# Moving the first hidden group of batch 0 ahead of the batch 2 scores on the tensor, scalar and vector engines

A Trainium2 kernel in raw Bass, reviewed for correctness before it was run.

## The reference

~~~python
import numpy as np
import jax
import jax.numpy as jnp
def _softmax(x, axis=-1):
    return jax.nn.softmax(x, axis=axis)
def _gelu(x):
    return jax.nn.gelu(x, approximate=True)
def _silu(x):
    return jax.nn.silu(x)
def _sigmoid(x):
    return jax.nn.sigmoid(x)
def _layernorm(x, axis=-1, eps=1e-05):
    m = jnp.mean(x, axis=axis, keepdims=True)
    v = jnp.var(x, axis=axis, keepdims=True)
    return (x - m) / jnp.sqrt(v + eps)
def _scatter_add(tgt, idx, src, axis=0):
    return tgt.at[idx].add(src)
def _segment_sum(src, seg, n):
    return jax.ops.segment_sum(src, seg, n)
kernel_name = 'mk_xattn_ffn_d1_seqx_r4_86066b'
def setup_inputs(seed: int=0):
    np.random.seed(seed)
    _w = jnp.asarray
    def _rec_inputs():
        import jax
        import jax.numpy as jnp
        _rk = jax.random.key(seed)
        x = 7.22e-05 + 1 * jax.random.normal(jax.random.fold_in(_rk, 1), (4, 512, 512), jnp.float32)
        _lenS = 512 - jax.random.randint(jax.random.fold_in(_rk, 7), (4,), 0, max(1, 512 // 4) + 1, jnp.int32)
        _lenS2 = 512 - jax.random.randint(jax.random.fold_in(_rk, 8), (4,), 0, max(1, 512 // 4) + 1, jnp.int32)
        _ctx_1024P = jax.random.normal(jax.random.fold_in(_rk, 11), (4, 16, 256), jnp.float32)
        _ctx_1024c = jax.random.dirichlet(jax.random.fold_in(_rk, 511), 0.3 * jnp.ones((16,), jnp.float32), (4, 512))
        _ctx_1024t = jnp.einsum('bsk,bkd->bsd', _ctx_1024c, _ctx_1024P)
        _ctx_1024t = _ctx_1024t * jax.lax.rsqrt(jnp.mean(jnp.square(_ctx_1024t)) + 1e-12) * 0.953939
        ctx_1024 = 2.81802e-05 + 1.00001 * (_ctx_1024t + 0.3 * jax.random.normal(jax.random.fold_in(_rk, 611), (4, 512, 256), jnp.float32))
        return (x, ctx_1024)
    x, ctx_1024 = _rec_inputs()
    def _L0_xattn_setup():
        import jax, jax.numpy as jnp
        import numpy as np
        key = jax.random.key(seed)
        ks = jax.random.split(key, 6)
        B, L, N, C, D = (8, 128, 512, 256, 128)
        return {'teacher_logits': jax.random.normal(ks[0], (B, L, N), dtype=jnp.float32), 'teacher_features': jax.random.normal(ks[1], (B, N, C), dtype=jnp.float32), 'Wq': jax.random.normal(ks[2], (D, C), dtype=jnp.float32) * (1.0 / np.sqrt(C)), 'bq': jnp.zeros((D,), dtype=jnp.float32), 'Wk': jax.random.normal(ks[3], (D, C), dtype=jnp.float32) * (1.0 / np.sqrt(C)), 'bk': jnp.zeros((D,), dtype=jnp.float32)}
    _L0_xattn_all = _L0_xattn_setup()
    _L0_xattn_in = {k: v for k, v in _L0_xattn_all.items() if k in ('Wq', 'bq', 'Wk', 'bk')}
    del _L0_xattn_all
    def _L0_ffn_setup():
        import jax, jax.numpy as jnp
        import numpy as np
        EPS = 1e-08
        def _bit_quant(w):
            scale = jnp.maximum(jnp.mean(jnp.abs(w)), EPS)
            w_ternary = jnp.clip(jnp.round(w / scale), -1.0, 1.0)
            return w + jax.lax.stop_gradient(w_ternary - w)
        key = jax.random.key(seed)
        k = jax.random.split(key, 5)
        emb, dff = (512, 2048)
        B, S = (4, 512)
        x = jax.random.normal(k[0], (B, S, emb), dtype=jnp.float32)
        w1 = jax.random.normal(k[1], (dff, emb), dtype=jnp.float32) * 0.02
        b1 = jax.random.normal(k[2], (dff,), dtype=jnp.float32) * 0.02
        w2 = jax.random.normal(k[3], (emb, dff), dtype=jnp.float32) * 0.02
        b2 = jax.random.normal(k[4], (emb,), dtype=jnp.float32) * 0.02
        return {'x': x, 'w1': w1, 'b1': b1, 'w2': w2, 'b2': b2}
    _L0_ffn_all = _L0_ffn_setup()
    _L0_ffn_in = {k: v for k, v in _L0_ffn_all.items() if k in ('w1', 'b1', 'w2', 'b2')}
    del _L0_ffn_all
    return {'x': x, 'ctx_1024': ctx_1024, 'L0_xattn_Wq': _L0_xattn_in['Wq'], 'L0_xattn_bq': _L0_xattn_in['bq'], 'L0_xattn_Wk': _L0_xattn_in['Wk'], 'L0_xattn_bk': _L0_xattn_in['bk'], 'L0_ffn_w1': _L0_ffn_in['w1'], 'L0_ffn_b1': _L0_ffn_in['b1'], 'L0_ffn_w2': _L0_ffn_in['w2'], 'L0_ffn_b2': _L0_ffn_in['b2']}
def reference(x, ctx_1024, L0_xattn_Wq, L0_xattn_bq, L0_xattn_Wk, L0_xattn_bk, L0_ffn_w1, L0_ffn_b1, L0_ffn_w2, L0_ffn_b2):
    import jax
    import jax.numpy as jnp
    def _L0_xattn_ref(teacher_logits, teacher_features, Wq, bq, Wk, bk):
        import jax, jax.numpy as jnp
        import numpy as np
        query = jnp.einsum('bnc,dc->bnd', teacher_features, Wq) + bq
        key = jnp.einsum('bnc,dc->bnd', teacher_features, Wk) + bk
        energy = jnp.einsum('bnd,bmd->bnm', query, key)
        attention = jax.nn.softmax(energy, axis=-1)
        x_m = jnp.einsum('bln,bmn->blm', teacher_logits, attention)
        return x_m
    def _L0_ffn_ref(x, w1, b1, w2, b2):
        import jax, jax.numpy as jnp
        import numpy as np
        EPS = 1e-08
        def _bit_quant(w):
            scale = jnp.maximum(jnp.mean(jnp.abs(w)), EPS)
            w_ternary = jnp.clip(jnp.round(w / scale), -1.0, 1.0)
            return w + jax.lax.stop_gradient(w_ternary - w)
        w1q = _bit_quant(w1)
        w2q = _bit_quant(w2)
        h = jnp.einsum('bsd,fd->bsf', x, w1q) + b1
        h = jax.nn.gelu(h, approximate=False)
        return jnp.einsum('bsf,df->bsd', h, w2q) + b2
    x = x + _L0_xattn_ref(_layernorm(x, axis=-1), ctx_1024, L0_xattn_Wq, L0_xattn_bq, L0_xattn_Wk, L0_xattn_bk)
    x = x + _L0_ffn_ref(_layernorm(x, axis=-1), L0_ffn_w1, L0_ffn_b1, L0_ffn_w2, L0_ffn_b2)
    return x
_drawn_inputs = setup_inputs
def setup_inputs(seed=0):
    import zlib
    import numpy as np
    out = dict(_drawn_inputs(seed))
    spreads = {'L0_xattn_bq': (0.0, 0.1), 'L0_xattn_bk': (0.0, 2.0)}
    factors = {'L0_ffn_b1': 57.884, 'L0_ffn_b2': 64.0}
    for name, (base, spread) in spreads.items():
        noise = np.random.default_rng([zlib.crc32(name.encode()), seed]).standard_normal(out[name].shape)
        drawn = base * np.exp(spread * noise) if base else spread * noise
        out[name] = jnp.asarray(drawn.astype(out[name].dtype))
    for name, factor in factors.items():
        out[name] = (out[name] * factor).astype(out[name].dtype)
    return out
~~~

## The kernel before

This version passed the check below.

Parts that the change does not touch are left out, as marked.

~~~python
from contextlib import ExitStack
import concourse.bass as bass
from concourse import mybir
from concourse.alu_op_type import AluOpType as ALU
ACT = mybir.ActivationFunctionType
AX = mybir.AxisListType
F32 = mybir.dt.float32
F16 = mybir.dt.float16
F32R = mybir.dt.float32r
U8 = mybir.dt.uint8
I32 = mybir.dt.int32
LN_SCALE = 2.0 ** 10
PROB_SCALE = 2.0 ** 15
HIDDEN_TOP = 2.0 ** 14
LN_EPS = 1e-5
QUANT_EPS = 1e-8
WARM_UP = 10
ROUND = 1.5 * 2.0 ** 23
UPPER_BITS = -(1 << 12)
def xattn_ffn(nc, x, ctx_in, Wq, bq, Wk, bk, w1, b1, w2, b2, out):
    B, L, D = x.shape
    C = ctx_in.shape[2]
    H = Wq.shape[0]
    F = w1.shape[0]
    P = 128
    NT = L // P
    NC = C // P
    ND = D // P
    NF = F // P
    Q = 4
    R = P // Q
    NCH = 8
    WN = F * D // P
    CH = WN // NCH
    GROUPS = NF // 4
    EARLY = 2
    LAST = B - 1
    B1, W1, W2 = 0, 1, 2
    assert ctx_in.shape[1] == L and D == L and H == P and D == ND * P and B == 4
    with ExitStack() as stack:
        def sb(name, shape, dt=F32):
            return stack.enter_context(nc.sbuf_tensor(name, shape, dt))
        def sem(name):
            return stack.enter_context(nc.semaphore(name))
# ... lines 45 to 61 left out
        WT = sb("WT", [P, 2, NC, H])
# ... lines 63 to 96 left out
        ST = 2 * NT * D
# ... lines 98 to 101 left out
        N_TERNARY = 4
# ... lines 103 to 126 left out
        ps_t = [stack.enter_context(nc.psum_tensor(f"ps_t{i}", [P, L], F32)) for i in range(4)]
        ps_e = [stack.enter_context(nc.psum_tensor(f"ps_e{i}", [P, L], F32)) for i in range(4)]
# ... lines 129 to 163 left out
        stats2_done, mv2_done = sem("stats2_done"), sem("mv2_done")
        max_done, inv_done, x2_done, y_done = sem("max_done"), sem("inv_done"), sem("x2_done"), sem("y_done")
        b1_total_read = sem("b1_total_read")
        abs_row_done, total_read, inv_scale_done = sem("abs_row_done"), sem("total_read"), sem("inv_scale_done")
        tern_done = sem("tern_done")
        bound_step, h_scale_done = sem("bound_step"), sem("h_scale_done")
        x2_lo_done, xn_lo_done, probs_lo_done = sem("x2_lo_done"), sem("xn_lo_done"), sem("probs_lo_done")
        bank_read = [sem(f"bank_read{j}") for j in range(4)]
        N_PROBS0, N_PROBS1 = 0, 1
        def n_hidden(b, g):
            return 2 + GROUPS * b + g
        def qk_bank(b, s):
            if b == 0:
# ... lines 177 to 189 left out
        HALVES = (slice(0, D // 2), slice(D // 2, D))
        LAST_BANKS = (ps_e[3], ps_e[0])
# ... lines 192 to 397 left out
        def _(pe):
# ... lines 399 to 422 left out
            PARTS = ((0, 0), (0, 1), (1, 0))
# ... lines 424 to 433 left out
            def scores_by_parts(tiles, free):
                pe.wait_ge(qk_upper_done, 1)
                pe.wait_ge(qk_lower_done, 1)
                for t in tiles:
# ... lines 438 to 441 left out
                    mm.then_inc(scores_ready, 1)
            def scores(b, tiles, free):
                pe.wait_ge(qkT_done, 2 * b + 3 if b else 2)
                for t in tiles:
# ... lines 446 to 469 left out
            def attend(b, free, tiles):
                for t in tiles:
# ... lines 472 to 474 left out
                            if t == 0 and b < EARLY:
                                if n == 0 and j == 0 and b == 0:
                                    pe.wait_ge(xnT_hi_done, ND)
                                if b == 1 and j == 0 and n < 2:
                                    pe.wait_ge(xn1T_here[n], 16)
                                if n == 0:
                                    pe.wait_ge(probsT_hi_done, NT * b + j + 1)
                                if n == 1 and b == 0:
                                    pe.wait_ge(xn0_read, j + 1)
                                if n == 2:
                                    pe.wait_ge(bank_read[j], (N_PROBS1 if b else N_PROBS0) + 1)
                            if t == 0 and b >= EARLY and n == 0 and j == 0:
                                pe.wait_ge(xnT_here[b - EARLY], 32)
                                pe.wait_ge(probsT_here[b - EARLY], 32)
                            mm = nc.tensor.matmul(attn_bank(b, t)[:], xnT(b)[:, u, j, t * P:(t + 1) * P],
                                                  probsT(b)[:, v, j], start=(n == 0 and j == 0),
                                                  stop=(n == 2 and j == NT - 1))
                    mm.then_inc(attn_ready, 1)
            def hidden(b, g):
                if g == 0:
                    pe.wait_ge(x2T_here[b], 32 if b else 64)
                for t in range(4):
                    if b == 0 and t % 2 == 0:
                        pe.wait_ge(w1T_here[2 * g + t // 2], 16)
                    if b == 0 and g == 0 and t == 2:
                        pe.wait_ge(total_read, W1)
                        total(W2, ps_t[3])
                        pe.wait_ge(b1_total_read, 1)
                    if b == 0 and g == 0 and t == 3:
                        pe.wait_ge(total_read, W2)
                    pe.wait_ge(bank_read[t], n_hidden(b, g))
                    k = g * 4 + t
                    for v in range(2):
                        for j in range(ND):
                            mm = nc.tensor.matmul(ps_t[t][:], w1T[:, k, j], x2T[:, b % 2, v, :, j],
                                                  start=(v == 0 and j == 0), stop=(v == 1 and j == ND - 1))
                    mm.then_inc(hidden_ready, 1)
            def first_output():
                for k in range(NF):
                    if k % 2 == 0:
                        pe.wait_ge(w2T_here[k // 2], 16)
                    pe.wait_ge(bank_read[k % 4], n_hidden(0, k // 4) + 1)
                    for t in range(NT):
                        if k == 0:
                            pe.wait_ge(exp_done, NT * EARLY + t + 1)
                        for part in (gT_hi, gT_lo):
                            mm = nc.tensor.matmul(y_bank(0, t)[:], part[:, k, t * P:(t + 1) * P], w2T[:, k],
                                                  start=(k == 0 and part is gT_hi), stop=(k == NF - 1 and part is gT_lo))
                        if k == NF - 1:
                            mm.then_inc(y_ready, 1)
            def output(b, t):
                pe.wait_ge(y_done, NT * b + t - 1)
                for k in range(NF):
                    if t == 0:
                        pe.wait_ge(bank_read[k % 4], n_hidden(b, k // 4) + 1)
                    for part in (gT_hi, gT_lo):
                        mm = nc.tensor.matmul(y_bank(b, t)[:], part[:, k, t * P:(t + 1) * P], w2T[:, k],
                                              start=(k == 0 and part is gT_hi), stop=(k == NF - 1 and part is gT_lo))
                mm.then_inc(y_ready, 1)
            def last_output(half, columns):
                for k in range(NF):
                    for part in (gT_hi, gT_lo):
                        mm = nc.tensor.matmul(LAST_BANKS[half][:, columns], part[:, k, (NT - 1) * P:NT * P],
                                              w2T[:, k, columns], start=(k == 0 and part is gT_hi),
                                              stop=(k == NF - 1 and part is gT_lo))
                mm.then_inc(y_ready, 1)
            pe.wait_ge(zeros_done, 1)
            for _ in range(WARM_UP):
                nc.tensor.matmul(ps_e[0][:], gT_lo[:, 0, 0:P], gT_lo[:, 0], start=True, stop=True)
            pe.wait_ge(ident_done, 1)
            pe.wait_ge(W_here, 16 * 2)
            for s in range(2):
                for k in range(NC):
                    mm = nc.tensor.transpose(ps_e[2][:, (2 * s + k) * P:(2 * s + k + 1) * P],
                                             W_columns[:, s, k], ident[:])
            mm.then_inc(WT_ready, 1)
            first_projection()
            pe.wait_ge(b1_here, 16)
            nc.tensor.transpose(ps_e[3][:, 0:NF], b1_rows[:], ident[0:NF, 0:NF]).then_inc(b1T_ready, 1)
            def free(t):
                if t == 1:
                    pe.wait_ge(qkT_done, 3)
                if t == 3:
                    pe.wait_ge(b1_col_done, 1)
            scores(0, range(NT), free)
            project(1, lambda k: None)
            turn_first_xn()
            turn_probs(0)
            scores(1, range(NT), lambda t: pe.wait_ge(xn0_read, t + 1))
            attend(0, lambda t: pe.wait_ge(exp_done, NT + t + 1), [0, 1, 2])
            turn_probs(1)
            attend(0, lambda t: pe.wait_ge(exp_done, NT + t + 1), [3])
            attend(1, lambda t: pe.wait_ge(x2_done, t + 1), [0, 1])
            pe.wait_ge(bank_read[2], N_PROBS1 + 1)
            total(B1, ps_t[2])
            pe.wait_ge(bank_read[3], N_PROBS1 + 1)
            total(W1, ps_t[3])
            attend(1, lambda t: pe.wait_ge(x2_done, t + 1), [2])
            project(2, lambda s: pe.wait_ge(bank_read[s], N_PROBS1 + 1))
            attend(1, lambda t: pe.wait_ge(x2_done, t + 1), [3])
            scores(2, range(NT), lambda t: pe.wait_ge(x2_done, NT + t + 1))
            def scores_free(b):
                def free(t):
                    if t >= 2:
                        pe.wait_ge(exp_done, NT * b + t - 1)
                return free
            def attend_free(b):
                def free(t):
                    if b == EARLY and t < 2:
                        pe.wait_ge(y_done, t + 1)
                    elif t < 2:
                        pe.wait_ge(exp_done, NT * b + t + 3)
                    else:
                        pe.wait_ge(x2_done, NT * b + t - 1)
                return free
            for g in range(GROUPS):
                hidden(0, g)
            first_output()
            for b in (1, 2):
                a = b + 1
                hidden(b, 0)
                attend(a, attend_free(a), [0])
                hidden(b, 1)
                attend(a, attend_free(a), [1])
                hidden(b, 2)
                attend(a, attend_free(a), [2, 3])
                hidden(b, 3)
                if b == 1:
                    project_by_parts(lambda s: pe.wait_ge(x2_done, NT * 2 + s + 3))
                    output(b, 0)
                    scores_by_parts((0, 1), scores_free(3))
                    output(b, 1)
                    scores_by_parts((2, 3), scores_free(3))
                    output(b, 2)
                    output(b, 3)
                else:
                    for t in range(NT):
                        output(b, t)
            for g in range(GROUPS):
                hidden(LAST, g)
            for t in range(NT - 1):
                output(LAST, t)
            for half, columns in enumerate(HALVES):
                if half == 0:
                    pe.wait_ge(y_done, NT * LAST + 2)
                else:
                    pe.wait_ge(x2_done, NT * B)
                last_output(half, columns)
        @block.scalar
        def _(act):
            def copy_first_qk():
                for s, columns, n in ((1, slice(0, L), 1), (0, slice(0, P), 2), (0, slice(P, L), 2)):
                    act.wait_ge(qk_ready, n)
                    nc.scalar.activation(qkT[:, s, columns], qk_bank(0, s)[:, columns], ACT.Identity,
                                         bias=bqk[:, s:s + 1]).then_inc(qkT_done, 1)
            def copy_qk(b):
                for s in range(2):
                    act.wait_ge(qk_ready, 2 * b + s + 1)
                    nc.scalar.activation(qkT[:, s], qk_bank(b, s)[:], ACT.Identity,
                                         bias=bqk[:, s:s + 1]).then_inc(qkT_done, 1)
            def exps(b, tiles=range(NT)):
                for t in tiles:
                    act.wait_ge(max_done, NT * b + t + 1)
                    nc.scalar.activation(probs[:, t], scores_bank(b, t)[:], ACT.Exp, bias=row_max[:, t:t + 1],
                                         accum_out=row_sum[:, t:t + 1]).then_inc(exp_done, 1)
            def high_turned_probs(b):
                for j in range(NT):
                    act.wait_ge(probsT_ready, NT * b + j + 1)
                    nc.scalar.copy(probsT(b)[:, 0, j], ps_t[j][:]).then_inc(probsT_hi_done, 1)
            def high_turned_xn():
                for j in range(ND):
                    act.wait_ge(xnT_ready, j + 1)
                    nc.scalar.copy(xnT(0)[:, 0, j], ps_e[j][:]).then_inc(xnT_hi_done, 1)
            def high_second_xn():
                for t in range(NT):
                    act.wait_ge(xn_done, NT + t + 1)
                    nc.scalar.copy(stage_tile(xn_stage(1), 0, t), by_blocks(xn[:, t])).then_inc(xn1_hi_done, 1)
            def high_x2(b, tiles=range(NT)):
                if b == 1:
                    act.wait_ge(w1T_here[6], 16)
                    act.wait_ge(w1T_here[7], 16)
                elif b == 2:
                    for n in range(N_TERNARY):
                        act.wait_ge(w2T_here[NCH - 1 - n], 16)
                elif b == 3:
                    act.wait_ge(x2T_here[1], 32)
                for t in tiles:
                    act.wait_ge(x2n_done, NT * b + t + 1)
                    nc.scalar.copy(x2_stage_tile(b, 0, t), by_blocks(x2n[:, t])).then_inc(x2_hi_done, 1)
            def high_xn(b):
                if b == EARLY:
                    act.wait_ge(tern_done, 2 * NCH)
                else:
                    act.wait_ge(xnT_here[0], 32)
                    act.wait_ge(probsT_here[0], 32)
                for t in range(NT):
                    act.wait_ge(xn_done, NT * b + t + 1)
                    nc.scalar.copy(stage_tile(xn_stage(b), 0, t), by_blocks(xn[:, t])).then_inc(xn_hi_done, 1)
            def high_probs(b):
                for t in range(NT):
                    act.wait_ge(probs_done, NT * b + t + 1)
                    nc.scalar.copy(stage_tile(probs_stage(b), 0, t), by_blocks(probs[:, t])).then_inc(probs_hi_done, 1)
            def sum_abs(m, chunks):
                flat = raws[m][:].rearrange("p a b -> p (a b)")
                for c in chunks:
                    if c % (NCH // 2) == 0:
                        act.wait_ge(w_here[m][c // (NCH // 2)], 16 * 2)
                    if m or c:
                        act.wait_ge(abs_done, NCH * m + c)
                    nc.scalar.activation(abs_out[:], flat[:, c * CH:(c + 1) * CH], ACT.Abs,
                                         accum_out=abs_sum[:, m, c:c + 1]).then_inc(abs_done, 1)
            def gelus(b, g):
                for pair in range(2):
                    for t in (2 * pair, 2 * pair + 1):
                        k = 4 * g + t
                        act.wait_ge(hidden_ready, NF * b + k + 1)
                        nc.scalar.activation(ps_t[t][:], ps_t[t][:], ACT.Gelu, scale=1.0 / LN_SCALE,
                                             bias=b1_col[:, k:k + 1]).then_inc(gelu_done, 1)
                    for t in (2 * pair, 2 * pair + 1):
                        k = 4 * g + t
                        act.wait_ge(gelu_done, NF * b + k + 1)
                        nc.scalar.activation(gT_hi[:, k], ps_t[t][:], ACT.Identity,
                                             scale=h_scale[:, 0:1]).then_inc(gT_hi_done, 1)
            act.dma_start(W_raw[:, 0, :], Wq).then_inc(W_here, 16)
            act.dma_start(W_raw[:, 1, :], Wk).then_inc(W_here, 16)
            act.dma_start(bqk[:, 0:1], bq.rearrange("(p a) -> p a", a=1)).then_inc(bqk_here, 16)
            act.dma_start(bqk[:, 1:2], bk.rearrange("(p a) -> p a", a=1)).then_inc(bqk_here, 16)
            act.dma_start(b1_rows[:], b1_view).then_inc(b1_here, 16)
            act.wait_ge(WT_ready, 1)
            nc.scalar.copy(WT[:].rearrange("p s k h -> p (s k h)"), ps_e[2][:]).then_inc(WT_done, 1)
            act.wait_ge(bqk_here, 16 * 2)
            copy_first_qk()
            exps(0)
            copy_qk(1)
            high_turned_xn()
            high_turned_probs(0)
            exps(1, (0, 1))
            high_second_xn()
            exps(1, (2, 3))
            sum_abs(0, (0, 1, 2))
            high_turned_probs(1)
            sum_abs(0, range(3, NCH))
            high_x2(0)
            sum_abs(1, range(7))
            copy_qk(2)
            sum_abs(1, (7,))
            exps(2)
            act.wait_ge(h_scale_done, 1)
            for g in range(GROUPS):
                gelus(0, g)
            high_x2(1)
            high_xn(2)
            high_probs(2)
            for g in range(GROUPS):
                gelus(1, g)
            copy_qk(3)
            high_x2(2)
            exps(3, (0, 1))
            high_xn(3)
            exps(3, (2, 3))
            high_probs(3)
            for g in range(GROUPS):
                gelus(2, g)
            high_x2(3)
            for g in range(GROUPS):
                gelus(3, g)
        @block.vector
        def _(dve):
            def copy_turned_ctx0():
                for k, done in enumerate((ctx0T_done, ctxT_ready)):
                    dve.wait_ge(ctx0T_ready, k + 1)
                    nc.vector.tensor_copy(ctxT[:, k], ps_t[k][:]).then_inc(done, 1)
            def turn_ctx(b):
                dve.wait_ge(ctx_here, 16 * Q * b)
                dve.wait_ge(qk_ready, 2 * b)
                nc.vector.transpose(ctxT[:].rearrange("p k (tb r) -> p tb k r", r=R),
                                    ctx_sb[:].rearrange("p tb (c k) -> p tb k c", c=R)).then_inc(ctxT_ready, 1)
            def low_turned_probs(b, tiles=range(NT)):
                for j in tiles:
                    dve.wait_ge(probsT_hi_done, NT * b + j + 1)
                    nc.vector.tensor_tensor(probsT(b)[:, 1, j], ps_t[j][:], probsT(b)[:, 0, j],
                                            ALU.subtract).then_inc(bank_read[j], 1)
            def low_turned_xn():
                for j in range(ND):
                    dve.wait_ge(xnT_hi_done, j + 1)
                    nc.vector.tensor_tensor(xnT(0)[:, 1, j], ps_e[j][:], xnT(0)[:, 0, j],
                                            ALU.subtract).then_inc(xn0_read, 1)
            def low_second_xn(tiles):
                for t in tiles:
                    dve.wait_ge(xn1_hi_done, t + 1)
                    nc.vector.tensor_tensor(stage_tile(xn_stage(1), 1, t), by_blocks(xn[:, t]),
                                            stage_tile(xn_stage(1), 0, t), ALU.subtract).then_inc(xn1_lo_done, 1)
            def low_x2(b, tiles=range(NT)):
                if b == 3:
                    dve.wait_ge(x2T_here[1], 32)
                for t in tiles:
                    dve.wait_ge(x2_hi_done, NT * b + t + 1)
                    nc.vector.tensor_tensor(x2_stage_tile(b, 1, t), by_blocks(x2n[:, t]),
                                            x2_stage_tile(b, 0, t), ALU.subtract).then_inc(x2_lo_done, 1)
            def low_xn(b):
                if b > EARLY:
                    dve.wait_ge(xnT_here[0], 32)
                    dve.wait_ge(probsT_here[0], 32)
                for t in range(NT):
                    dve.wait_ge(xn_hi_done, NT * (b - EARLY) + t + 1)
                    nc.vector.tensor_tensor(stage_tile(xn_stage(b), 1, t), by_blocks(xn[:, t]),
                                            stage_tile(xn_stage(b), 0, t), ALU.subtract).then_inc(xn_lo_done, 1)
            def low_probs(b):
                for t in range(NT):
                    dve.wait_ge(probs_hi_done, NT * (b - EARLY) + t + 1)
                    nc.vector.tensor_tensor(stage_tile(probs_stage(b), 1, t), by_blocks(probs[:, t]),
                                            stage_tile(probs_stage(b), 0, t), ALU.subtract).then_inc(probs_lo_done, 1)
            def cut(out_t, in_t, done):
                nc.vector.tensor_scalar(out_t.bitcast(I32), in_t.bitcast(I32), UPPER_BITS, None,
                                        ALU.bitwise_and).then_inc(done, 1)
            def cut_W():
                dve.wait_ge(ctxT_ready, B)
                cut(W_cut, WT[:].rearrange("p s k h -> p (s k h)"), W_cut_done)
            def cut_ctx():
                dve.wait_ge(W_parts_done, 2)
                cut(ctx_cut, ctxT[:].rearrange("p k l -> p (k l)"), ctx_cut_done)
            def split_qk():
                dve.wait_ge(qkT_done, 2 * B + 1)
                dve.wait_ge(ctx_parts_done, 2)
                flat = qkT[:].rearrange("p s l -> p (s l)")
                cut(qk_cut, flat, qk_cut_done)
                dve.wait_ge(qk_cut_done, 1)
                nc.vector.tensor_tensor(qk_parts[:, 1].rearrange("p s l -> p (s l)"), flat, qk_cut,
                                        ALU.subtract).then_inc(qk_lower_done, 1)
            def maximum(b, t):
                dve.wait_ge(scores_ready, NT * b + t + 1)
                nc.vector.tensor_reduce(row_max[:, t:t + 1], scores_bank(b, t)[:], AX.X, ALU.max,
                                        negate=True).then_inc(max_done, 1)
            def inverse(b, t):
                dve.wait_ge(exp_done, NT * b + t + 1)
                nc.vector.reciprocal(row_inv[:, t:t + 1], row_sum[:, t:t + 1]).then_inc(inv_done, 1)
            def scaled_moments(c, mv_t, ve, nm, step):
                nc.vector.tensor_scalar(ve[:, c], mv_t[:, c, 1], LN_EPS, LN_SCALE ** -2, ALU.add, ALU.mult).then_inc(step, 1)
                nc.vector.tensor_scalar(nm[:, c], mv_t[:, c, 0], -1.0, None, ALU.mult).then_inc(step, 1)
            def moments(b):
                dve.wait_ge(x_here[b], 16)
                for t in range(NT):
                    nc.vector.bn_stats(stats[:, t], x_sb[:, b, t]).then_inc(stats_done, 1)
                for t in range(NT):
                    dve.wait_ge(stats_done, NT * b + t + 1)
                    nc.vector.bn_aggr(mv[:, t], stats[:, t]).then_inc(mv_done, 1)
                if b:
                    dve.wait_ge(xn_done, NT * b)
                dve.wait_ge(mv_done, NT * (b + 1))
                scaled_moments(slice(0, NT), mv, var_eps, neg_mean, ln_step)
            def residual(b, t):
                dve.wait_ge(attn_ready, NT * b + t + 1)
                nc.vector.scalar_tensor_tensor(out=x_sb[:, b, t], in0=attn_bank(b, t)[:],
                                               scalar=1.0 / (LN_SCALE * PROB_SCALE), in1=x_sb[:, b, t],
                                               op0=ALU.mult, op1=ALU.add).then_inc(x2_done, 1)
            def moments2(b, t):
                dve.wait_ge(x2_done, NT * b + t + 1)
                nc.vector.bn_stats(stats2[:, t], x_sb[:, b, t]).then_inc(stats2_done, 1)
            def aggregate2(b, tiles=range(NT)):
# ... lines 834 to 848 left out
                dve.wait_ge(total_read, m)
                nc.vector.reciprocal(inv_scale[:, m - 1:m], scale[:, m - 1:m]).then_inc(inv_scale_done, 1)
            def b1_columns():
                dve.wait_ge(b1T_ready, 1)
                nc.vector.tensor_copy(b1_col[:], ps_e[3][:, 0:NF]).then_inc(b1_col_done, 1)
                nc.vector.memset(ones[:], 1.0).then_inc(ones_done, 1)
                dve.wait_ge(b1_col_done, 1)
                nc.vector.tensor_scalar(b1_abs[:].bitcast(I32), b1_col[:].bitcast(I32), 0x7FFFFFFF, None,
                                        ALU.bitwise_and).then_inc(b1_abs_done, 1)
                dve.wait_ge(b1_abs_done, 1)
                nc.vector.tensor_reduce(abs_row[:, B1:B1 + 1], b1_abs[:], AX.X, ALU.add).then_inc(abs_row_done, 1)
            def scale_gelu():
                dve.wait_ge(total_ready, B1 + 1)
                nc.vector.tensor_scalar(bound[:], ps_t[2][:, 0:1], float(D + 1), None, ALU.add).then_inc(b1_total_read, 1)
                dve.wait_ge(b1_total_read, 1)
                nc.vector.tensor_scalar(bound[:].bitcast(I32), bound[:].bitcast(I32), 0x7F800000, None,
                                        ALU.bitwise_and).then_inc(bound_step, 1)
                dve.wait_ge(bound_step, 1)
                nc.vector.tensor_scalar(h_unscale[:], bound[:], 1.0 / HIDDEN_TOP, None, ALU.mult).then_inc(bound_step, 1)
                dve.wait_ge(bound_step, 2)
                nc.vector.reciprocal(h_scale[:], h_unscale[:]).then_inc(h_scale_done, 1)
            def quantise(m, c):
                n = NCH * m + c
                dve.wait_ge(rounded, n + 1)
                whole = chunk_whole(m, c)
                if m == 0:
                    out_t, in_t = whole, whole
                else:
                    if c == 0:
                        for i in range(NCH // 2, NCH):
                            dve.wait_ge(w1T_here[i], 16)
                    if c >= N_TERNARY:
                        dve.wait_ge(w2T_here[c - N_TERNARY], 16)
                    out_t = w2_ternary[:, c % N_TERNARY].rearrange("p (k j f) -> p k j f", k=2, j=ND)
                    in_t = whole.rearrange("p j (k f) -> p k j f", k=2)
                nc.vector.tensor_scalar(out_t, in_t, -1.0, 1.0, ALU.max, ALU.min).then_inc(tern_done, 1)
            def low_gelus(b, tiles):
                for k in tiles:
                    t = k % 4
                    dve.wait_ge(gT_hi_done, NF * b + k + 1)
                    nc.vector.scalar_tensor_tensor(out=gT_lo[:, k], in0=ps_t[t][:], scalar=h_scale[:, 0:1],
                                                   in1=gT_hi[:, k], op0=ALU.mult, op1=ALU.subtract).then_inc(bank_read[t], 1)
            def result(b, t):
                dve.wait_ge(y_ready, NT * b + t + 1)
                dve.wait_ge(b2_added, NT * b + t + 1)
                nc.vector.scalar_tensor_tensor(out=x_sb[:, b, t], in0=y_bank(b, t)[:],
                                               scalar=h_unscale[:, 0:1], in1=x_sb[:, b, t],
                                               op0=ALU.mult, op1=ALU.add).then_inc(y_done, 1)
            nc.vector.memset(gT_lo[:, 0], 0.0).then_inc(zeros_done, 1)
            nc.vector.memset(minus_half[:], -0.5).then_inc(minus_half_done, 1)
            copy_turned_ctx0()
            moments(0)
            b1_columns()
            turn_ctx(1)
            maximum(0, 0)
            maximum(0, 1)
            maximum(0, 2)
            inverse(0, 0)
            maximum(0, 3)
            for t in range(1, NT):
                inverse(0, t)
            moments(1)
            low_turned_xn()
            maximum(1, 0)
            maximum(1, 1)
            low_turned_probs(0)
            maximum(1, 2)
            maximum(1, 3)
            inverse(1, 0)
            inverse(1, 1)
            low_second_xn((0, 1))
            inverse(1, 2)
            inverse(1, 3)
            low_second_xn((2, 3))
            residual(0, 0)
            moments2(0, 0)
            residual(0, 1)
            moments2(0, 1)
            aggregate2(0, (0, 1))
            residual(0, 2)
            moments2(0, 2)
            low_turned_probs(1)
            residual(0, 3)
            moments2(0, 3)
            aggregate2(0, (2, 3))
            turn_ctx(2)
            abs_rows(W1)
            low_x2(0, (0, 1))
            quantiser_scale(W1, ps_t[3])
            residual(1, 0)
            low_x2(0, (2, 3))
            quantise(0, 0)
            scale_gelu()
            residual(1, 1)
            quantise(0, 1)
            residual(1, 2)
            quantise(0, 2)
            abs_rows(W2)
            residual(1, 3)
            quantise(0, 3)
            for t in range(NT):
                maximum(2, t)
            quantise(0, 4)
            quantiser_scale(W2, ps_t[3])
            for t in range(NT):
                inverse(2, t)
            quantise(0, 5)
            moments2(1, 0)
            moments2(1, 1)
            quantise(0, 6)
            low_gelus(0, (0, 1))
            quantise(0, 7)
            low_gelus(0, (2, 3))
            low_gelus(0, (4, 5))
            quantise(1, 0)
            low_gelus(0, (6, 7))
            quantise(1, 1)
            quantise(1, 2)
            low_gelus(0, (8, 9))
            quantise(1, 3)
            low_gelus(0, (10, 11))
            quantise(1, 4)
            low_gelus(0, (12, 13))
            quantise(1, 5)
            quantise(1, 6)
            low_gelus(0, (14, 15))
            quantise(1, 7)
            moments2(1, 2)
            moments2(1, 3)
            aggregate2(1)
            moments(2)
            turn_ctx(3)
            cut_W()
            low_x2(1)
            low_xn(2)
            low_probs(2)
            for t in range(NT):
                result(0, t)
            cut_ctx()
            low_gelus(1, range(0, 4))
            residual(2, 0)
            moments2(2, 0)
            moments(3)
            low_gelus(1, range(4, 8))
            residual(2, 1)
            moments2(2, 1)
            low_gelus(1, range(8, 12))
            residual(2, 2)
            moments2(2, 2)
            residual(2, 3)
            moments2(2, 3)
            aggregate2(2)
            low_gelus(1, range(12, 16))
            split_qk()
            result(1, 0)
            maximum(3, 0)
            maximum(3, 1)
            low_x2(2)
            inverse(3, 0)
            inverse(3, 1)
            low_xn(3)
            result(1, 1)
            maximum(3, 2)
            maximum(3, 3)
            inverse(3, 2)
            inverse(3, 3)
            result(1, 2)
            low_probs(3)
            result(1, 3)
            low_gelus(2, range(0, 4))
            residual(3, 0)
            moments2(3, 0)
            low_gelus(2, range(4, 8))
            residual(3, 1)
            moments2(3, 1)
            low_gelus(2, range(8, 12))
            residual(3, 2)
            moments2(3, 2)
            residual(3, 3)
            moments2(3, 3)
            aggregate2(3)
            low_gelus(2, range(12, 16))
            result(2, 0)
            low_x2(3)
            for t in range(1, NT):
                result(2, t)
            low_gelus(3, range(NF))
            for t in range(NT - 1):
                result(LAST, t)
            for n, columns in enumerate(HALVES):
                dve.wait_ge(y_ready, NT * B + n)
                dve.wait_ge(b2_added, NT * B)
                nc.vector.scalar_tensor_tensor(out=x_sb[:, LAST, NT - 1, columns],
                                               in0=LAST_BANKS[n][:, columns], scalar=h_unscale[:, 0:1],
                                               in1=x_sb[:, LAST, NT - 1, columns],
                                               op0=ALU.mult, op1=ALU.add).then_inc(y_done, 1)
_INS = ["x", "ctx_1024", "L0_xattn_Wq", "L0_xattn_bq", "L0_xattn_Wk", "L0_xattn_bk",
        "L0_ffn_w1", "L0_ffn_b1", "L0_ffn_w2", "L0_ffn_b2"]
def kernel(**inputs):
    import numpy as np
    import concourse.bacc as bacc
    from concourse.bass_utils import run_bass_kernel_spmd
    nc = bacc.Bacc("TRN2", target_bir_lowering=False, num_devices=1, dynamic_dma_scratch_size=4096)
    arrays, args = {}, []
    for name in _INS:
        a = np.ascontiguousarray(inputs[name])
        arrays[f"in_{name}"] = a
        args.append(nc.dram_tensor(f"in_{name}", a.shape, mybir.dt.from_np(a.dtype), kind="ExternalInput").ap())
    shape = arrays["in_x"].shape
    out = nc.dram_tensor("out", shape, F32, kind="ExternalOutput").ap()
    xattn_ffn(nc, *args, out)
    r = run_bass_kernel_spmd(nc, [arrays], core_ids=[0])
    return r.results[0]["out"]
~~~

## The change

The change starts the feed-forward part of batch 0 earlier. The tensor engine runs `hidden(0, 0)` before `scores(2, ...)`, and the scalar engine runs `gelus(0, 0)` before `exps(2)`. The vector queue is re-cut to match: the W2 scale and the first low parts of the GELU move forward, and the batch 2 maxima and inverses fall between the quantising steps. The aim is to keep the three engines busy while the ternary weights are still being prepared.

~~~diff
--- before.py
+++ after.py
@@ -571,9 +571,8 @@
             total(W1, ps_t[3])
             attend(1, lambda t: pe.wait_ge(x2_done, t + 1), [2])
             project(2, lambda s: pe.wait_ge(bank_read[s], N_PROBS1 + 1))
             attend(1, lambda t: pe.wait_ge(x2_done, t + 1), [3])
-            scores(2, range(NT), lambda t: pe.wait_ge(x2_done, NT + t + 1))
             def scores_free(b):
                 def free(t):
                     if t >= 2:
                         pe.wait_ge(exp_done, NT * b + t - 1)
@@ -586,9 +585,11 @@
                         pe.wait_ge(exp_done, NT * b + t + 3)
                     else:
                         pe.wait_ge(x2_done, NT * b + t - 1)
                 return free
-            for g in range(GROUPS):
+            hidden(0, 0)
+            scores(2, range(NT), lambda t: pe.wait_ge(x2_done, NT + t + 1))
+            for g in range(1, GROUPS):
                 hidden(0, g)
             first_output()
             for b in (1, 2):
                 a = b + 1
@@ -717,11 +718,12 @@
             high_x2(0)
             sum_abs(1, range(7))
             copy_qk(2)
             sum_abs(1, (7,))
+            act.wait_ge(h_scale_done, 1)
+            gelus(0, 0)
             exps(2)
-            act.wait_ge(h_scale_done, 1)
-            for g in range(GROUPS):
+            for g in range(1, GROUPS):
                 gelus(0, g)
             high_x2(1)
             high_xn(2)
             high_probs(2)
@@ -945,21 +947,23 @@
             quantise(0, 2)
             abs_rows(W2)
             residual(1, 3)
             quantise(0, 3)
-            for t in range(NT):
-                maximum(2, t)
             quantise(0, 4)
             quantiser_scale(W2, ps_t[3])
+            moments2(1, 0)
+            moments2(1, 1)
+            quantise(0, 5)
+            low_gelus(0, (0, 1))
+            quantise(0, 6)
+            maximum(2, 0)
+            maximum(2, 1)
+            low_gelus(0, (2, 3))
+            maximum(2, 2)
+            maximum(2, 3)
+            quantise(0, 7)
             for t in range(NT):
                 inverse(2, t)
-            quantise(0, 5)
-            moments2(1, 0)
-            moments2(1, 1)
-            quantise(0, 6)
-            low_gelus(0, (0, 1))
-            quantise(0, 7)
-            low_gelus(0, (2, 3))
             low_gelus(0, (4, 5))
             quantise(1, 0)
             low_gelus(0, (6, 7))
             quantise(1, 1)
~~~

## The check

The check is the build for the chip, then a run in the instruction-level simulator with its race detector on. The run must end, and the outputs must be finite and agree with the reference within bounds. The ways it can end:

A. it passes
B. a data race: two accesses to the same memory (SBUF, PSUM or DRAM) that nothing orders, a PSUM bank conflict among them
C. a semaphore race: a wait that different increments can meet, or an increment or clear that is not ordered with a wait and can change what the wait sees
D. deadlock or hang: instructions wait on each other for ever, whether the build finds the cycle, the simulator stops, or the run times out
E. NaN or inf turns up in an output or on the way
F. wrong values: finite, but they differ from the reference by more than the check allows
G. a read of memory that was never written or still holds another tile's data, or an access out of bounds
H. the build refuses the kernel: no space, an operand or instruction that the hardware rules do not allow, or a check of the builder such as low-precision accumulation
I. the chip stops the program with an error

## The review, before the run

**Deadlock over the new order.** `hidden(0, 0)` at t == 3 waits `total_read` for W2. That comes from `quantiser_scale(W2, ps_t[3])` on the vector engine. The batch 2 maxima, which now need `hidden(0, 0)` to finish, have been moved behind it, so this does not close a cycle.

`total(W2)` at t == 2 needs the W2 sums. ACT finishes them in `sum_abs(1, (7,))`, before its new wait on `h_scale_done`. `scale_gelu()` runs much earlier on DVE.

`low_gelus(0, (0, 1))` needs `gelus(0, 0)`, which needs `hidden_ready` 1 and 2. `maximum(2, 0)` needs `scores(2)`, which needs `qkT_done` 7 and `x2_done` 5 to 8. All of these are reachable. `inverse(2, t)` needs `exp_done` 9 to 12, and ACT reaches `exps(2)` after `gelus(0, 0)`.

One point is not visible. `quantise(0, 5)` to `quantise(0, 7)` now precede `inverse(2, t)`. If the omitted producer of `rounded` normalises the batch 2 probabilities before those chunks, it would hang.

**Counts.** Each of `max_done`, `exp_done`, `gelu_done`, `gT_hi_done` and `tern_done` still rises in its own order on one engine. The thresholds NT * 2 + t + 1 and k + 1 still name the same instructions.

**ps_e banks.** `scores(2)` keeps its wait on `x2_done`. `first_output` still waits `exp_done, NT * EARLY + t + 1`. Safe.

**row_max, row_sum, probs, stats2.** Writers and readers keep their relative order. `moments2(1, 0)` stays behind `aggregate2(0, ...)` and `residual(1, ...)`. Safe.

**gT_hi and gT_lo.** The warm-up reads of `gT_lo` are far ahead on PE. `first_output` waits `bank_read`. No new exposure is visible.

**ps_t[0] and ps_t[1].** This is the place that deserves the least trust.

- `project(2, lambda s: pe.wait_ge(bank_read[s], N_PROBS1 + 1))` takes bank s of ps_t once `bank_read[s]` is 2. The `ps_e` banks hold the attention of batch 1, and `ps_t[2]` and `ps_t[3]` hold the totals, so `qk_bank(2, s)` is `ps_t[s]`.
- ACT reads those banks in `copy_qk(2)`, behind `sum_abs(1, range(7))`. It signals only `qkT_done`, never `bank_read`.
- `hidden(0, 0)` writes `ps_t[t]` after `pe.wait_ge(bank_read[t], n_hidden(b, g))`. `n_hidden(0, 0)` is 2, the same value that admitted `project(2)`. The two increments come from `low_turned_probs(0)` and `low_turned_probs(1)`, so this wait says nothing about `copy_qk(2)`.

In the old order `scores(2)` stood between them. Its `pe.wait_ge(qkT_done, 2 * b + 3 if b else 2)`, which is 7, held PE until both copies were done. That wait now comes after `hidden(0, 0)`.

The remaining waits before t = 0 and t = 1 do not replace it:

- `x2T_here[0]` depends on `high_x2(0)` and `low_x2(0)`. On ACT, `high_x2(0)` precedes `copy_qk(2)`.
- `w1T_here[0]` depends on `quantise(0, 0)`, and so on the W1 total and `sum_abs(0)`, also earlier on ACT.
- The DVE steps up to `quantise(0, 0)` wait on `qk_ready`, `attn_ready` and similar, never on `qkT_done`.
- `total(W2)` does imply `copy_qk(2)`, through `sum_abs(1, (7,))`, but only from t == 2.

So the PE writes of `ps_t[0]` and `ps_t[1]` for k = 0 and 1 are unordered with the ACT reads of batch 2's query and key. The overlap is likely in time too. By the Trainium skill's ScalarE page at about 0.83 ns per element, seven 1024-column sums take around 7 µs or more before `copy_qk(2)` starts. If PE wins, qkT for batch 2 is filled with hidden values. If they coincide, it is a bank collision under the Trainium skill's PSUM page. The race detector should report it first.

**Numerics, dtypes, shapes.** No operand changed.

Chances: A 5%, B 86%, C 1%, D 4%, E 1%, F 2%, G 1%, H 0%, I 0%.

Forecast: B

## The result

The version failed with a data race.

~~~text
PsumBankConflict: PSUM bank conflict (core 0): PE WRITE(ps_t0) and the earlier Activation READ(ps_t0) both use PSUM bank 0, partitions 0-31, and nothing orders them: the earlier instruction is Activation instruction #55 and engine PE is only synchronized with Activation instructions through #47. Two engines may not access one 2048-byte PSUM bank within the same 32-partition quadrant at the same time, reads included and whether or not their bytes overlap (here partitions 0-127 on Activation and 0-127 on PE): the bank is one single-ported RAM per partition and the hardware does not arbitrate. On trn2 the NEFF runs to completion and NRT reports TRAINIUM_NC_ERROR_TYPE_PSUM_COLLISION (NRT_EXEC_COMPLETED_WITH_ERR, code 1004), a colliding read can return corrupted data and a colliding Activation or DVE write is mostly dropped; measured for every pairing of a PE write, an Activation read or write and a DVE read or write in one block, clean across quadrants and across banks. Order the two with a semaphore wait, or put them on different banks. (neuron-cc's scheduler fences such pairs, in a pass concourse does not run; Tile serializes the accesses to each PSUM bank.)
Prior Instruction I-2150 : ACT Activation wait:S[qk_ready]>=5 out=[dt.float32@qkT_set:[[1024, 128], [1, 512]]] in=[dt.float32@ps_t0_set:[[512, 128], [1, 512]], dt.float32@bqk_set:[[2, 128], [1, 1]], 1, 0] func=ActivationFunctionType.Identity  update:S[qkT_done]++1
Current Instruction I-665 :  PE Matmult wait:S[bank_read0]>=2 out=[dt.float32@ps_t0_set:[[512, 128], [1, 512]]] in=[dt.float16@x2T_set:[[8192, 128], [1024, 2], [1, 256]], dt.float16@w1T_set:[[8192, 128], [1, 128]]] start_tensor_calc=True stop_tensor_calc=False tile_size=(128, 128) tile_position=(0, 0) 
~~~

## The repair

A later version passed the same check. Against the failing version:

~~~diff
--- before.py
+++ after.py
@@ -580,18 +580,19 @@
             def attend_free(b):
                 def free(t):
                     if b == EARLY and t < 2:
                         pe.wait_ge(y_done, t + 1)
                     elif t < 2:
                         pe.wait_ge(exp_done, NT * b + t + 3)
                     else:
                         pe.wait_ge(x2_done, NT * b + t - 1)
                 return free
+            pe.wait_ge(qkT_done, 2 * EARLY + 3)
             hidden(0, 0)
             scores(2, range(NT), lambda t: pe.wait_ge(x2_done, NT + t + 1))
             for g in range(1, GROUPS):
                 hidden(0, g)
             first_output()
             for b in (1, 2):
                 a = b + 1
                 hidden(b, 0)
                 attend(a, attend_free(a), [0])
~~~

## Why

The fault is on the tensor queue. The change places `hidden(0, 0)` before `scores(2, range(NT), ...)`, so batch 0's first hidden matmuls write `ps_t` banks from which the scalar engine may not yet have copied batch 2's query and key.

The two instructions in the message are these:

- The earlier one is an Activation waiting `S[qk_ready]>=5`, which writes `qkT` and reads `ps_t0`. In `copy_qk` the wait is `2 * b + s + 1`, which is 5 for b = 2 and s = 0.
- The later one is a matmul waiting `S[bank_read0]>=2`, reading `x2T` and `w1T` and writing `ps_t0`. That is `hidden(0, 0)` at t = 0, because `n_hidden(0, 0)` is 2 + GROUPS * 0 + 0 = 2.

The value 2 does not guard this hand-over. The two increments of `bank_read[0]` come from `low_turned_probs(0)` and `low_turned_probs(1)`. `project(2, ...)` entered the bank on the same value, `N_PROBS1 + 1`. The next increment comes from `low_gelus`. `copy_qk` signals only `qkT_done`.

Before the change, `scores(2, ...)` opened with `pe.wait_ge(qkT_done, 2 * b + 3 if b else 2)`, which is 7 for b = 2. It stood ahead of every `hidden(0, g)`, so it also protected the bank, though it is written as a data wait. After the change the wait comes too late.

The message says PE is synchronized with Activation only through #47, and the copy is #55. The queue has five `dma_start` instructions, then 42 activations up to the end of `high_x2(0)`, then seven from `sum_abs(1, range(7))`, then the copy. If waits take no number of their own, the copy is 5 + 42 + 7 + 1 = 55. #47 is then the last activation of `high_x2(0)`. This fits the wait on `x2T_here[0]`: PE knows that the staged x2 is finished, and nothing later on ACT.

The repair is one line before `hidden(0, 0)`: `pe.wait_ge(qkT_done, 2 * EARLY + 3)`. With EARLY = 2 it waits for 7. `copy_first_qk` gives 3 increments, `copy_qk(1)` gives 2 and `copy_qk(2)` gives 2. All come from ACT in program order, so 7 means that both copies have completed. That covers `ps_t[1]` as well as `ps_t[0]`.

This is a cure, not a silencing: it restores the missing order between reader and writer. It adds no cycle: `project(2, ...)`, which feeds `copy_qk(2)`, stands earlier on PE, and the repaired version ran to its end. The same wait inside `scores(2, ...)` is now redundant.

The moved lines on the scalar and vector queues are not the cause. The repair leaves them as they are, and that version passed.

The evidence does not settle whether `ps_t1` would have been reported too, since the message reports one conflict alone. It also does not show how the instructions lay in time, what values would have resulted, or how much of the earlier start the added wait gives back.

## On a chip

It can do harm on a chip: the Trainium skill's PSUM page measures a PE write against a ScalarE read of one bank and quadrant as a collision that ends with status 1004 and can corrupt the read, and the tool message says the same. By the code, a PE write that lands before the copy would also put hidden values into batch 2's `qkT`. Whether the two would meet in time on a given run is not shown.

## The review in hindsight

The review forecast B and named the pair that the tool reported. The deciding step was asking who raises `bank_read`: "The two increments come from `low_turned_probs(0)` and `low_turned_probs(1)`, so this wait says nothing about `copy_qk(2)`." It then found the wait on 7 in `scores(2)` that used to protect the bank, and saw that it now comes after `hidden(0, 0)`.

It also checked the waits that might have replaced it. Its remark that "On ACT, `high_x2(0)` precedes `copy_qk(2)`" agrees with the tool's #47 against #55.

The estimate of about 7 µs was not needed for the forecast, since the message rests on missing order and not on measured overlap. No real flaw shows in the argument.

## What to carry to other kernels

When a block moves ahead of another on one engine's queue, list the waits in the block it overtakes and ask what each one protected for the code behind it. A wait written for data, here `qkT_done` for the scores, may also be the only thing that says a PSUM bank has been read. On a semaphore that is not cleared, a threshold that admitted the previous writer will admit the next one too, so list the readers between the two writers, and check which of them raise the bank's semaphore and whether the next threshold counts them.
